# A change to a kernel

A Trainium2 kernel in raw Bass. Each change is traced through the code before it is run; then its result is given, and at the end why.

## The inputs

From the reference program:

~~~python
kernel_name = 'mk_early_fusion_d2_tok_img768_r4_703fcb'
~~~

The reference program's inputs, by name, type and shape:

~~~text
x: float32 [16, 3, 96, 96]
txt: float32 [16, 32, 192]
L0_tok_W: float32 [192, 768]
L0_attn_norm_scale: float32 [192]
L0_attn_norm_bias: float32 [192]
L0_attn_W_attn: float32 [192, 576]
L0_attn_b_attn: float32 [576]
L0_attn_W_proj: float32 [192, 192]
L0_attn_b_proj: float32 [192]
L0_attn_sinks: float32 [12]
L0_attn_rezero: float32 [1]
L0_ffn_Wr: float32 [16, 192]
L0_ffn_W1: float32 [16, 192, 768]
L0_ffn_b1: float32 [16, 768]
L0_ffn_W2: float32 [16, 768, 192]
L0_ffn_b2: float32 [16, 192]
L1_attn_qkv_weight: float32 [576, 192]
L1_attn_qkv_bias: float32 [576]
L1_attn_proj_weight: float32 [192, 192]
L1_attn_proj_bias: float32 [192]
L1_ffn_enc_w: float32 [192, 64]
L1_ffn_enc_b: float32 [64]
L1_ffn_sw_w: float32 [64, 8]
L1_ffn_sw_b: float32 [8]
L1_ffn_w1: float32 [8, 192, 64]
L1_ffn_b1: float32 [8, 64]
L1_ffn_w2: float32 [8, 64, 192]
L1_ffn_b2: float32 [8, 192]
~~~

## The kernel

This version passes the check below. Parts that the changes do not touch are left out, as marked.

~~~python
from contextlib import ExitStack
import concourse.bass as bass
from concourse import mybir
ALU = mybir.AluOpType
ACT = mybir.ActivationFunctionType
F32 = mybir.dt.float32
BF16 = mybir.dt.bfloat16
AX_X = mybir.AxisListType.X
P = 128
B = 16
NPATCH = 36
NTXT = 32
T = NPATCH + NTXT
C = 192
C1 = C - P
HEADS = 12
HD = C // HEADS
# ... lines 18 to 20 left out
PF = 6
# ... lines 22 to 27 stand in the diff
MASKED = -1.0e30
def fusion_kernel(nc, t, out):
    with ExitStack() as ctx:
        def sb(name, shape, dt=F32):
            return ctx.enter_context(nc.sbuf_tensor(name, shape, dt))
        def sem(name):
            return ctx.enter_context(nc.semaphore(name))
        bank = [ctx.enter_context(nc.psum_tensor(f"bank{i}", [P, 512], F32)) for i in range(8)]
        ident = sb("ident", [P, P])
# ... lines 37 to 42 left out
        patches = sb("patches", [P, PF, B // 2, P])
# ... lines 44 to 54 left out
        enc_w0, enc_w1 = sb("enc_w0", [P, R1]), sb("enc_w1", [C1 + 1, R1])
        sw_w = sb("sw_w", [R1 + 1, E1])
        f1_w0, f1_w1 = sb("f1_w0", [P, E1 * R1]), sb("f1_w1", [C1 + 1, E1 * R1])
# ... lines 58 to 64 stand in the diff
        mean, rstd = sb("mean", [T, B]), sb("rstd", [T, B])
        xn = sb("xn", [T, C])
        xT0, xT1 = sb("xT0", [P, T]), sb("xT1", [C1 + 1, T])
# ... lines 68 to 80 left out
        XT0, XT1 = sb("XT0", [P, B * T]), sb("XT1", [C1 + 1, B * T])
        encT = sb("encT", [R1 + 1, T])
        lg = sb("lg", [T, B, E0])
        r1, r2, r3 = (sb(f"route{i}", [T, B, E0]) for i in range(3))
        one_hot1 = sb("one_hot1", [T, B, E1])
        oneT = sb("oneT", [E1, B * T])
# ... lines 87 to 103 stand in the diff
             "filled", "patch_ps", "patch_sb", "stats_done", "sqrt_done", "ln_step", "ln_done", "xn_done", "xT_ps",
# ... lines 105 to 107 left out
        (f_xT_ps, f_xT_sb, f_hadd, f_enc_ps, f_enc_sb, f_log_ps, f_route, f_exp, gate_done,
         f_hid_ps, f_hid_sb, f_y_ps, f_acc, oneT_ps, oneT_sb, oneTc_sb, mask_ps, gm_done, yout_done) = (sem(x) for x in (
# ... lines 110 to 115 stand in the diff
            (qkv_w0[0][:, :], t["qkv0"][0:P]), (qkv_w1[0][0:C1, :], t["qkv0"][P:C]), (qkv_w1[0][C1:C1 + 1, :], t["bqkv0"]),
# ... lines 117 to 119 left out
            (mask_in[:, :], t["mask"]), (sel_in[:, :], t["sel"]),
# ... lines 121 to 127 stand in the diff
            (sw_w[0:R1, :], t["sww"]), (sw_w[R1:R1 + 1, :], t["swb"]),
# ... lines 129 to 155 stand in the diff
        @block.gpsimd
        def _(pool):
            nc.gpsimd.memset(qk[:, :, :], 0.0).then_inc(filled, 1)
            nc.gpsimd.memset(kT[:, :, :, :], 0.0).then_inc(filled, 1)
            nc.gpsimd.memset(v_all[:, :, :, :], 1.0).then_inc(filled, 1)
            nc.gpsimd.memset(xT1[:, :], 1.0).then_inc(filled, 1)
# ... lines 162 to 169 stand in the diff
                    pool.wait_ge(qkT_ps, b)
                nc.gpsimd.tensor_tensor(qk[:, :, 0:HD], rope_a[:, :, :], rope_b[:, :, :],
                                        ALU.add).then_inc(qk_done, 1)
            rope_add(0)
            with pool.Fori(1, B) as b:
                rope_add(b)
# ... lines 176 to 188 stand in the diff
                act.wait_ge(ln_step, 10 * k + 5)
                nc.scalar.activation(lnv[:, 5, :], lnv[:, 4, :], ACT.Sqrt).then_inc(sqrt_done, 1)
            def attention(l):
                base = l * B
                def evac_qk(b):
                    act.wait_ge(qkT_ps, base + b + 1)
                    act.wait_ge(s_ps, base + b)
                    nc.scalar.copy(qT[2 * SLOT:P, :, :], bank[3][2 * SLOT:P, 0:NG * T]).then_inc(q_sb, 1)
# ... lines 197 to 199 left out
                def evac_x(b):
# ... lines 201 to 207 left out
                    else:
                        nc.scalar.copy(xT0[:, :], bank[0][:, 0:T]).then_inc(xT_sb, 1)
# ... lines 210 to 246 left out
                with act.Fori(3, B) as s:
# ... lines 248 to 254 stand in the diff
            sqrt_var(1)
            def keep_x0(b):
                act.wait_ge(xT_ps, B + b + 1)
# ... lines 258 to 283 stand in the diff
            def keep_x1(b):
                act.wait_ge(xT_ps, 3 * B + b + 1)
                act.wait_ge(f_enc_ps, b)
                nc.scalar.copy(XT0[:, bass.ds(b * T, T)], bank[0][:, 0:T]).then_inc(f_xT_sb, 1)
                nc.scalar.copy(XT1[0:C1, bass.ds(b * T, T)], bank[0][0:C1, T:2 * T]).then_inc(f_xT_sb, 1)
                act.wait_ge(f_enc_ps, b + 1)
                act.wait_ge(f_log_ps, B + b)
                nc.scalar.copy(encT[0:R1, :], bank[1][0:R1, 0:T]).then_inc(f_enc_sb, 1)
# ... lines 292 to 307 stand in the diff
                nc.vector.bn_stats(stats[:, b, :], h[:, b, :]).then_inc(stats_done, 1)
            def ln(k, rows):
                dve.wait_ge(stats_done, rows)
                n = 10 * k
                add, sub, mul = ALU.add, ALU.subtract, ALU.mult
                nc.vector.tensor_tensor(lnv[:, 0, :], stats[:, :, 1], stats[:, :, 4], add).then_inc(ln_step, 1)
                nc.vector.tensor_tensor(lnv[:, 1, :], stats[:, :, 1], stats[:, :, 4], sub).then_inc(ln_step, 1)
                nc.vector.tensor_tensor(lnv[:, 3, :], stats[:, :, 2], stats[:, :, 5], add).then_inc(ln_step, 1)
# ... lines 316 to 318 left out
                nc.vector.tensor_scalar(lnv[:, 6, :], lnv[:, 3, :], 1.0 / C, EPS, mul, add).then_inc(ln_done, 1)
                dve.wait_ge(ln_done, 2 * k + 2)
                dve.wait_ge(ln_step, n + 4)
                nc.vector.tensor_tensor(lnv[:, 4, :], lnv[:, 6, :], lnv[:, 2, :], add).then_inc(ln_step, 1)
# ... lines 323 to 327 left out
                nc.vector.tensor_tensor(lnv[:, 2, :], lnv[:, 1, :], lnv[:, 5, :], add).then_inc(ln_step, 1)
# ... lines 329 to 338 left out
            def attention(l):
# ... lines 340 to 350 left out
                def row_max(b):
# ... lines 352 to 362 left out
                    for j in range(2):
                        ins = nc.vector.tensor_tensor(
# ... lines 365 to 393 left out
                def weigh(b):
# ... lines 395 to 405 left out
                    nc.vector.tensor_tensor(o[:, :, :], x[:, :, 0:HD],
                                            rden[:, :].unsqueeze(2).to_broadcast([T, HEADS, HD]),
                                            ALU.mult).then_inc(o_done, 1)
# ... lines 409 to 424 left out
                with dve.Fori(3, B - 1) as s:
                    step(s)
# ... lines 427 to 436 stand in the diff
                dve.wait_ge(patch_ps, i + 1)
# ... lines 438 to 443 left out
            attention(0)
# ... lines 445 to 460 stand in the diff
            dve.wait_ge(f_exp, 1)
            nc.vector.tensor_reduce(rs[1][:, :], r1[:, :, :], AX_X, ALU.add).then_inc(f_route, 1)
            dve.wait_ge(f_route, 3)
            nc.vector.reciprocal(rs[2][:, :], rs[1][:, :]).then_inc(f_route, 1)
# ... lines 465 to 507 stand in the diff
            normalise(0, 3 * B)
            with dve.Fori(1, B) as b:
                normalise(b, 3 * B + b)
# ... lines 511 to 547 stand in the diff
            mm = nc.tensor.matmul
            def product(dst, pairs, last):
                for i, (lhsT, rhs) in enumerate(pairs):
                    ins = mm(dst, lhsT, rhs, start=(i == 0), stop=(i == len(pairs) - 1))
                if last is not None:
                    ins.then_inc(last, 1)
            def turn_x(b, n, frees):
                pe.wait_ge(xn_done, n)
                for free, free_at in frees:
                    if not isinstance(free_at, int) or free_at > 0:
                        pe.wait_ge(free, free_at)
                nc.tensor.transpose(bank[0][:, 0:T], xn[:, 0:P], ident[0:T, 0:T])
                nc.tensor.transpose(bank[0][0:C1, T:2 * T], xn[:, P:C], ident[0:T, 0:T]).then_inc(xT_ps, 1)
            def attention(l):
                base = l * B
                def turn_qk(b):
# ... lines 564 to 569 left out
                    for g in range(2 * NG):
                        ins = nc.tensor.transpose(bank[3][:, g * T:(g + 1) * T],
# ... lines 572 to 574 left out
                def turn_p(b):
                    pe.wait_ge(e_done, base + b + 1)
                    pe.wait_ge(pT_sb, 2 * (base + b))
                    for i in range(HEADS):
                        ins = nc.tensor.transpose(bank[6 + i // 6][0:T, (i % 6) * T:(i % 6 + 1) * T], sc[:, i, :],
# ... lines 580 to 587 left out
                def scores(b):
# ... lines 589 to 592 left out
                    for g, a, z, half in parts:
                        col = (4 * g + a) * T - half * HALF
                        first = (g, a) in ((0, 0), (1, 2))
                        ins = mm(bank[4 + half][0:T, col:col + (z - a) * T], qT[:, g, :],
                                 kT[:, g, a:z, :].rearrange("p h t -> p (h t)"), start=True, stop=(l == 1),
                                 skip_group_check=True)
                        if l == 0:
                            ins = mm(bank[4 + half][0:T, col:col + (z - a) * T], ident16[:, :],
# ... lines 601 to 614 left out
                def values(b):
# ... lines 616 to 618 left out
                    for i in range(HEADS):
                        c = C + i * (HD + 1)
                        ins = mm(bank[2][0:T, c:c + HD + 1], pT[:, i, :], v_all[:, b, i, :], start=True, stop=True)
# ... lines 622 to 642 left out
                with pe.Fori(3, B) as s:
                    step(s)
# ... lines 645 to 651 stand in the diff
                product(bank[i % 2][0:100, 0:C], [(patches[:, c, i, 0:100], w_tok[:, c, :]) for c in range(PF)], patch_ps)
# ... lines 653 to 700 stand in the diff
            def route1(b):
                pe.wait_ge(f_enc_sb, b + 1)
# ... lines 703 to 718 stand in the diff
                    ins = nc.tensor.transpose(bank[g % 2][0:E1, j * T:(j + 1) * T], one_hot1[:, 4 * g + j, :], ident[0:T, 0:T])
                ins.then_inc(oneT_ps, 1)
            pe.wait_ge(oneT_sb, 4)
# ... lines 722 to 728 stand in the diff
                for c in range(RC):
                    pe.wait_ge(gm_done, g * RC + max(c - 1, 0))
                    product(bank[4 + c % 2][:, 0:G4], [(sel16[:, c, :], oneTc16[:, :])], mask_ps)
                pe.wait_ge(gm_done, (g + 1) * RC)
# ... lines 733 to 740 left out
def _layout(inputs):
# ... lines 742 to 765 left out
    ang = np.outer(np.arange(T, dtype=np.float32),
                   (1.0 / np.float32(10000.0) ** (np.arange(0, HD, 2, dtype=np.float32) / HD)).astype(np.float32))
    cos, sin = np.cos(ang).astype(np.float32), np.sin(ang).astype(np.float32)
    d["rope_c"] = f(np.repeat(cos, 2, axis=1))
# ... lines 770 to 776 stand in the diff
# ... lines 777 to 792 left out
~~~

## The check

Each version is built for the chip and then run in the instruction-level simulator with its race detector on. The run must end, and the outputs must be finite and agree with the reference within bounds. A version can fail by a data race, a semaphore race, a deadlock, NaN or inf, wrong values, a read of memory that it has not written, or a refusal by the build. The simulator fills memory that was never written with NaN and refuses most reads of bytes that still belong to an earlier tile.

## Change 1, to the kernel above

~~~diff
--- before.py
+++ after.py
@@ -22,6 +22,15 @@
 E0, F0 = 16, 768
 E1, R1 = 8, 64
 FC = F0 // P
+TOK = B * T
+TOPK = 2
+S = P
+NBLK = (TOPK * TOK + E0 * (S - 1)) // S
+NPICK = TOPK * B
+MAXB = -(-TOK // S)
+ROUND = 12582912.0
+U32 = mybir.dt.uint32
+I32 = mybir.dt.int32
 RC = E1 * R1 // P
 G4 = 4 * T
 EPS = 1e-5
@@ -58,7 +67,6 @@
         f1_w2 = sb("f1_w2", [P, RC, C])
         f1_b2 = sb("f1_b2", [E1, C])
         sel16 = sb("sel16", [E1, RC, P], BF16)
-        expert_no = sb("expert_no", [T, E0])
         h = sb("h", [T, B, C])
         stats = sb("stats", [T, B, 6])
         lnv = sb("lnv", [T, 8, B])
@@ -87,17 +95,53 @@
         oneTc = sb("oneTc", [E1, G4])
         oneTc16 = sb("oneTc16", [E1, G4], BF16)
         rs = [sb(f"rs{i}", [T, B]) for i in range(4)]
-        gate = sb("gate", [T, B, E0])
+        iota = sb("iota", [P, P])
+        tri_in = sb("tri_in", [T, T])
+        tri16, ones16 = sb("tri16", [T, T], BF16), sb("ones16", [T, T], BF16)
+        tick = sb("tick", [1, 1])
+        tok1, pad = sb("tok1", [T, 1]), sb("pad", [P, NBLK])
+        pick = [sb(f"pick{k}", [T, B, E0]) for k in range(TOPK)]
+        gates = sb("gates", [T, TOPK, B])
+        picks16 = sb("picks16", [T, B, E0], BF16)
+        total, run_a, run_b = (sb(x, [T, B, E0]) for x in ("total", "run_a", "run_b"))
+        limits = sb("limits", [T, MAXB])
+        over = sb("over", [T, E0, MAXB])
+        nblk, blk_a, blk_b, first_slot = (sb(x, [T, E0]) for x in ("nblk", "blk_a", "blk_b", "first_slot"))
+        place = sb("place", [T, B, E0])
+        slot, blk_of, in_blk = (sb(x, [T, TOPK, B]) for x in ("slot", "blk_of", "in_blk"))
+        in_hot = sb("in_hot", [T, NPICK, S], BF16)
+        blk_hot = sb("blk_hot", [T, NPICK, NBLK], BF16)
+        named = sb("named", [T, NPICK, 2, NBLK], BF16)
+        passed = sb("passed", [1, NBLK, E0])
+        expert_f = sb("expert_f", [1, NBLK])
+        expert_i = sb("expert_i", [1, NBLK], I32)
+        who = sb("who", [P, 2, NBLK])
+        wt = [sb(f"wt{i}", [P, NBLK]) for i in range(4)]
+        row_in, row_out = sb("row_in", [P, NBLK], U32), sb("row_out", [P, NBLK], U32)
+        idx_in = [sb(f"idx_in{i}", [P, 1], U32) for i in range(2)]
+        idx_out = [sb(f"idx_out{i}", [P, 1], U32) for i in range(2)]
+        xg = [sb(f"xg{i}", [P, C]) for i in range(2)]
+        xs0 = [sb(f"xs0_{i}", [P, S]) for i in range(2)]
+        xs1 = [sb(f"xs1_{i}", [C1 + 1, S]) for i in range(2)]
         w1a = [sb(f"w1a{i}", [P, F0]) for i in range(2)]
         w1b = [sb(f"w1b{i}", [C1 + 1, F0]) for i in range(2)]
         w2a = [sb(f"w2a{i}", [P, FC, C]) for i in range(2)]
-        b2a = [sb(f"b2a{i}", [1, C]) for i in range(2)]
-        ones_row = sb("ones_row", [1, T])
-        hT = [sb(f"hT{i}", [P, FC, G4]) for i in range(2)]
-        gm = sb("gm", [P, RC, G4])
+        b2a = [sb(f"b2a{i}", [P, C]) for i in range(2)]
+        hb = [sb(f"hb{i}", [P, FC, S]) for i in range(2)]
+        ys = [sb(f"ys{i}", [P, C]) for i in range(2)]
+        xn_all = sb("xn_all", [T, B, C])
         yout = sb("yout", [T, B, C])
-        const_in, moe_in0, moe_in1, out_sent = (sem(x) for x in ("const_in", "moe_in0", "moe_in1", "out_sent"))
-        moe_in = [moe_in0, moe_in1]
+        yk = [yout, xn_all]
+        pixels = patches[:, :, :, :].rearrange("p c i n -> p (c i n)")
+        hid, gm = (pixels[:, i * RC * G4:(i + 1) * RC * G4].rearrange("p (c n) -> p c n", c=RC) for i in range(2))
+        const_in, ln_stored, picks_in, out_sent = (sem(x) for x in ("const_in", "ln_stored", "picks_in", "out_sent"))
+        w_in = [sem(f"w_in{i}") for i in range(2)]
+        x_in = [sem(f"x_in{i}") for i in range(2)]
+        y_out = [sem(f"y_out{i}") for i in range(2)]
+        (ln_kept, pick_done, count_ps, sort_step, who_ready, who_ps, rows_ready, idx_set, xg_ps, xs_sb, hid_ps, hid_sb, who_part,
+         blk_ps, ys_done, moe_done) = (sem(x) for x in (
+             "ln_kept", "pick_done", "count_ps", "sort_step", "who_ready", "who_ps", "rows_ready", "idx_set", "xg_ps",
+             "xs_sb", "hid_ps", "hid_sb", "who_part", "blk_ps", "ys_done", "moe_done"))
         (filled, patch_ps, patch_sb, stats_done, sqrt_done, ln_step, ln_done, xn_done, xT_ps, xT_sb, qkv_ps, v_sb,
          rope_mul, qk_done, qkT_ps, q_sb, k_sb, s_ps, top_raw, top_done, s_sub, e_done, sink_done, pT_ps, pT_sb, o_ps,
          den_done, rden_done, o_done, oT_ps, oT_sb, y_ps, h_done) = (sem(x) for x in (
@@ -110,6 +154,8 @@
              "f_xT_ps", "f_xT_sb", "f_hadd", "f_enc_ps", "f_enc_sb", "f_log_ps", "f_route", "f_exp", "gate_done",
              "f_hid_ps", "f_hid_sb", "f_y_ps", "f_acc", "oneT_ps", "oneT_sb", "oneTc_sb", "mask_ps", "gm_done",
              "yout_done"))
+        ln_rows = nc.dram_tensor("ln_rows", (TOK, C), F32, kind="Internal").ap()
+        y_rows = nc.dram_tensor("y_rows", (TOPK * TOK + NBLK * S, C), F32, kind="Internal").ap()
         consts = [
             (w_tok[:, :, :], t["wtokT"]), (patches[:, :, :, :], t["patchT"]), (ident[:, :], t["ident"]),
             (h[NPATCH:T, :, :], t["txt"].rearrange("b n c -> n b c")),
@@ -121,7 +167,8 @@
             (proj_w0[0][:, :], t["proj0"][0:P]), (proj_w1[0][0:C1, :], t["proj0"][P:C]), (proj_w1[0][C1:C1 + 1, :], t["bproj0"]),
             (sinks[:, :], t["sinks"].to_broadcast([T, HEADS])), (rezero[:, :], t["rezero"].to_broadcast([T, 1])),
             (router0[:, :], t["wrT"][0:P]), (router1[:, :], t["wrT"][P:C]),
-            (expert_no[:, :], t["expert_no"].to_broadcast([T, E0])),
+            (iota[:, :], t["iota"].to_broadcast([P, P])), (tri_in[:, :], t["tri"]),
+            (tok1[:, :], t["tok1"]), (pad[:, :], t["pad"]),
             (qkv_w0[1][:, :], t["qkv1"][0:P]), (qkv_w1[1][0:C1, :], t["qkv1"][P:C]), (qkv_w1[1][C1:C1 + 1, :], t["bqkv1"]),
             (proj_w0[1][:, :], t["proj1"][0:P]), (proj_w1[1][0:C1, :], t["proj1"][P:C]), (proj_w1[1][C1:C1 + 1, :], t["bproj1"]),
             (enc_w0[:, :], t["encw"][0:P]), (enc_w1[0:C1, :], t["encw"][P:C]), (enc_w1[C1:C1 + 1, :], t["encb"]),
@@ -129,27 +176,43 @@
             (f1_w0[:, :], t["f1w1"][0:P]), (f1_w1[0:C1, :], t["f1w1"][P:C]), (f1_w1[C1:C1 + 1, :], t["f1b1"]),
             (f1_w2[:, :, :], t["f1w2"].rearrange("(c p) n -> p c n", p=P)), (f1_b2[:, :], t["f1b2"]),
         ]
+        FILLS = 10
         ALL_IN = 16 * len(consts)
+        def blk(m, k):
+            return 2 * m + k, k % 2, m + k // 2 + 1
+        def positive(x):
+            return not isinstance(x, int) or x > 0
         block = ctx.enter_context(nc.Block())
         @block.sync
         def _(sp):
             for dst, src in consts:
                 sp.dma_start(dst, src).then_inc(const_in, 16)
-            def load_expert(p, e, free):
-                if free is not None:
-                    sp.wait_ge(f_y_ps, free)
+            sp.wait_ge(ln_kept, B)
+            sp.dma_start(ln_rows.rearrange("(b t) c -> t b c", b=B), xn_all[:, :, :]).then_inc(ln_stored, 16)
+            def load_weights(m, k):
+                j, p, u = blk(m, k)
+                if positive(j - 1):
+                    sp.wait_ge(blk_ps, j - 1)
+                    sp.wait_ge(ys_done, j - 1)
+                e = sp.value_load(expert_i[0:1, bass.ds(j, 1)], min_val=0, max_val=E0 - 1)
                 w1 = t["w1"][bass.ds(e, 1), :, :].rearrange("o k f -> (o k) f")
                 w2 = t["w2"][bass.ds(e, 1), :, :].rearrange("o (c p) n -> (o p) c n", p=P)
-                sp.dma_start(w1a[p][:, :], w1[0:P]).then_inc(moe_in[p], 16)
-                sp.dma_start(w1b[p][0:C1, :], w1[P:C]).then_inc(moe_in[p], 16)
-                sp.dma_start(w1b[p][C1:C1 + 1, :], t["b1"][bass.ds(e, 1), :]).then_inc(moe_in[p], 16)
-                sp.dma_start(w2a[p][:, :, :], w2).then_inc(moe_in[p], 16)
-                sp.dma_start(b2a[p][:, :], t["b2"][bass.ds(e, 1), :]).then_inc(moe_in[p], 16)
-            load_expert(0, 0, None)
-            load_expert(1, 1, None)
-            with sp.Fori(2, E0 - 1, 2) as e:
-                for p in range(2):
-                    load_expert(p, e + p, B * (e + p - 1))
+                sp.dma_start(w1a[p][:, :], w1[0:P]).then_inc(w_in[p], 16)
+                sp.dma_start(w1b[p][0:C1, :], w1[P:C]).then_inc(w_in[p], 16)
+                sp.dma_start(w1b[p][C1:C1 + 1, :], t["b1"][bass.ds(e, 1), :]).then_inc(w_in[p], 16)
+                sp.dma_start(w2a[p][:, :, :], w2).then_inc(w_in[p], 16)
+                sp.dma_start(b2a[p][:, :], t["b2"][bass.ds(e, 1), :].to_broadcast([P, C])).then_inc(w_in[p], 16)
+            sp.wait_ge(who_ready, 1)
+            load_weights(0, 0)
+            load_weights(0, 1)
+            with sp.Fori(1, NBLK // 2) as m:
+                load_weights(m, 0)
+                load_weights(m, 1)
+            for p in range(2):
+                sp.wait_ge(y_out[p], 16 * (NBLK // 2))
+            for k in range(TOPK):
+                sp.dma_start(yk[k][:, :, :], y_rows[k * TOK:(k + 1) * TOK].rearrange("(b t) c -> t b c", b=B)) \
+                    .then_inc(picks_in, 16)
             sp.wait_ge(yout_done, B)
             sp.dma_start(out.rearrange("b n c -> n b c"), yout[:, :, :]).then_inc(out_sent, 16)
             sp.wait_ge(out_sent, 16)
@@ -162,8 +225,11 @@
             nc.gpsimd.memset(oT1[:, :], 1.0).then_inc(filled, 1)
             nc.gpsimd.memset(XT1[:, :], 1.0).then_inc(filled, 1)
             nc.gpsimd.memset(encT[:, :], 1.0).then_inc(filled, 1)
-            nc.gpsimd.memset(ones_row[:, :], 1.0).then_inc(filled, 1)
-            pool.wait_ge(filled, 8)
+            for p in range(2):
+                nc.gpsimd.memset(xs1[p][:, :], 1.0).then_inc(filled, 1)
+            nc.gpsimd.memset(ones16[:, :], 1.0).then_inc(filled, 1)
+            pool.wait_ge(filled, FILLS)
+            pool.wait_ge(const_in, ALL_IN)
             def rope_add(b):
                 pool.wait_ge(rope_mul, b + 1)
                 if not isinstance(b, int) or b:
@@ -176,13 +242,53 @@
             def add_ln(b):
                 pool.wait_ge(xn_done, B + b + 1)
                 nc.gpsimd.tensor_tensor(h[:, b, :], h[:, b, :], xn[:, :], ALU.add).then_inc(f_hadd, 1)
+                nc.gpsimd.tensor_copy(xn_all[:, b, :], xn[:, :]).then_inc(ln_kept, 1)
             with pool.Fori(0, B) as b:
                 add_ln(b)
-            with pool.Fori(0, B // 4) as g:
+            def take_waits():
+                nc.gpsimd.tensor_tensor(tick[:, :], tok1[0:1, 0:1], tok1[0:1, 0:1], ALU.add)
+            def fetch(m, k, n):
+                j, p, u = blk(m, k)
+                if positive(u - 1):
+                    pool.wait_ge(x_in[p], 16 * (u - 1))
+                    pool.wait_ge(xg_ps, j - 1)
+                pool.wait_ge(rows_ready, 1)
+                nc.gpsimd.tensor_copy(idx_in[p][:, :], row_in[:, bass.ds(j, 1)]).then_inc(idx_set, 1)
+                pool.wait_ge(idx_set, n)
+                pool.wait_ge(ln_stored, 16)
+                take_waits()
+                nc.gpsimd.indirect_dma_start(xg[p][:, :], None, ln_rows,
+                                             bass.IndirectOffsetOnAxis(idx_in[p][:, 0:1], 0)).then_inc(x_in[p], 16)
+            def store(m, k, n):
+                j, p, u = blk(m, k)
+                if positive(u - 1):
+                    pool.wait_ge(y_out[p], 16 * (u - 1))
+                pool.wait_ge(rows_ready, 1)
+                nc.gpsimd.tensor_copy(idx_out[p][:, :], row_out[:, bass.ds(j, 1)]).then_inc(idx_set, 1)
+                pool.wait_ge(idx_set, n)
+                pool.wait_ge(ys_done, j + 1)
+                take_waits()
+                nc.gpsimd.indirect_dma_start(y_rows, bass.IndirectOffsetOnAxis(idx_out[p][:, 0:1], 0), ys[p][:, :],
+                                             None).then_inc(y_out[p], 16)
+            fetch(0, 0, 1)
+            fetch(0, 1, 2)
+            for k in range(2):
+                fetch(0, k + 2, 2 * k + 3)
+                store(0, k, 2 * k + 4)
+            with pool.Fori(1, NBLK // 2 - 1) as m:
+                for k in range(2):
+                    fetch(m, k + 2, 4 * m + 2 * k + 3)
+                    store(m, k, 4 * m + 2 * k + 4)
+            for k in range(2):
+                store(NBLK // 2 - 1, k, 2 * NBLK - 1 + k)
+            def chunk_marks(g):
                 pool.wait_ge(oneT_sb, 4)
-                pool.wait_ge(f_y_ps, E0 * B + 4 * g)
+                pool.wait_ge(f_y_ps, 4 * g) if positive(g) else None
                 nc.gpsimd.tensor_copy(oneTc16[:, :], oneT[:, bass.ds(g * G4, G4)]).then_inc(oneTc_sb, 1)
                 nc.gpsimd.tensor_copy(oneTc[:, :], oneT[:, bass.ds(g * G4, G4)]).then_inc(oneTc_sb, 1)
+            chunk_marks(0)
+            with pool.Fori(1, B // 4) as g:
+                chunk_marks(g)
         @block.scalar
         def _(act):
             def sqrt_var(k):
@@ -248,7 +354,7 @@
                     step(s)
                 for s in range(B, B + 3):
                     step(s)
-            act.wait_ge(filled, 8)
+            act.wait_ge(filled, FILLS)
             act.wait_ge(const_in, ALL_IN)
             sqrt_var(0)
             attention(0)
@@ -258,26 +364,39 @@
                 act.wait_ge(f_log_ps, b)
                 nc.scalar.copy(xT0[:, :], bank[0][:, 0:T]).then_inc(f_xT_sb, 1)
                 nc.scalar.copy(xT1[0:C1, :], bank[0][0:C1, T:2 * T]).then_inc(f_xT_sb, 1)
-                nc.scalar.copy(XT0[:, bass.ds(b * T, T)], bank[0][:, 0:T]).then_inc(f_xT_sb, 1)
-                nc.scalar.copy(XT1[0:C1, bass.ds(b * T, T)], bank[0][0:C1, T:2 * T]).then_inc(f_xT_sb, 1)
             keep_x0(0)
             with act.Fori(1, B) as b:
                 keep_x0(b)
             act.wait_ge(f_route, 2)
             nc.scalar.activation(r1[:, :, :], r1[:, :, :], ACT.Exp).then_inc(f_exp, 1)
-            def gelus(e):
-                for g in range(4):
-                    for c in range(FC):
-                        act.wait_ge(f_hid_ps, (e * 4 + g) * FC + c + 1)
-                        if c == 0:
-                            if g >= 2:
-                                act.wait_ge(f_y_ps, e * B + 4 * (g - 1))
-                            else:
-                                act.wait_ge(f_y_ps, e * B)
-                        nc.scalar.activation(hT[g % 2][:, c, :], bank[c % 4][:, 0:G4], ACT.Gelu).then_inc(f_hid_sb, 1)
-            gelus(0)
-            with act.Fori(1, E0) as e:
-                gelus(e)
+            def keep_block(m, k):
+                j, p, u = blk(m, k)
+                act.wait_ge(xg_ps, j + 1)
+                if positive(j - 1):
+                    act.wait_ge(hid_ps, 2 * (j - 1))
+                nc.scalar.copy(xs0[p][:, :], bank[0][:, 0:S]).then_inc(xs_sb, 1)
+                nc.scalar.copy(xs1[p][0:C1, :], bank[0][0:C1, S:2 * S]).then_inc(xs_sb, 1)
+            def gelu_block(m, k):
+                j, p, u = blk(m, k)
+                if positive(j - 1):
+                    act.wait_ge(blk_ps, j - 1)
+                act.wait_ge(hid_ps, 2 * j + 1)
+                nc.scalar.activation(hb[p][:, 0:4, :].rearrange("p c s -> p (c s)"), bank[1 + 2 * p][:, 0:4 * S],
+                                     ACT.Gelu).then_inc(hid_sb, 1)
+                act.wait_ge(hid_ps, 2 * j + 2)
+                nc.scalar.activation(hb[p][:, 4:6, :].rearrange("p c s -> p (c s)"), bank[2 + 2 * p][:, 0:2 * S],
+                                     ACT.Gelu).then_inc(hid_sb, 1)
+            keep_block(0, 0)
+            keep_block(0, 1)
+            gelu_block(0, 0)
+            for k in range(1, 3):
+                keep_block(0, k + 1)
+                gelu_block(0, k)
+            with act.Fori(1, NBLK // 2 - 1) as m:
+                for k in range(1, 3):
+                    keep_block(m, k + 1)
+                    gelu_block(m, k)
+            gelu_block(NBLK // 2 - 1, 1)
             sqrt_var(2)
             attention(1)
             sqrt_var(3)
@@ -292,16 +411,19 @@
             keep_x1(0)
             with act.Fori(1, B) as b:
                 keep_x1(b)
-            act.wait_ge(f_route, 14)
+            act.wait_ge(f_route, 9)
             nc.scalar.activation(r1[:, :, 0:E1], r1[:, :, 0:E1], ACT.Exp).then_inc(f_exp, 1)
             for g in range(4):
                 act.wait_ge(oneT_ps, g + 1)
                 nc.scalar.copy(oneT[:, g * G4:(g + 1) * G4], bank[g % 2][0:E1, 0:G4]).then_inc(oneT_sb, 1)
-            with act.Fori(0, B // 4) as g:
-                act.wait_ge(f_y_ps, E0 * B + 4 * g)
+            def gelus(g):
+                act.wait_ge(f_y_ps, 4 * g) if positive(g) else None
                 for c in range(RC):
-                    act.wait_ge(f_hid_ps, E0 * 4 * FC + g * RC + c + 1)
-                    nc.scalar.activation(hT[0][:, c, :], bank[c][:, 0:G4], ACT.Gelu).then_inc(f_hid_sb, 1)
+                    act.wait_ge(f_hid_ps, g * RC + c + 1)
+                    nc.scalar.activation(hid[:, c, :], bank[c][:, 0:G4], ACT.Gelu).then_inc(f_hid_sb, 1)
+            gelus(0)
+            with act.Fori(1, B // 4) as g:
+                gelus(g)
         @block.vector
         def _(dve):
             def row_stats(b):
@@ -427,10 +549,11 @@
                 for s in range(B - 1, B + 3):
                     step(s)
             dve.wait_ge(const_in, ALL_IN)
-            dve.wait_ge(filled, 8)
+            dve.wait_ge(filled, FILLS)
             nc.vector.tensor_copy(ident16[:, :], ident[0:T, 0:T])
             nc.vector.tensor_copy(mask16[:, :].rearrange("p (h k) -> p h k", k=T),
                                   mask_in[:, :].unsqueeze(1).to_broadcast([T, 6, T]))
+            nc.vector.tensor_copy(tri16[:, :], tri_in[:, :])
             nc.vector.tensor_copy(sel16[:, :, :].rearrange("p c n -> p (c n)"), sel_in[:, :])
             nc.vector.tensor_scalar(sinks4[:, :], sinks[:, :], 4.0, None, ALU.mult)
             for i in range(B // 2):
@@ -445,16 +568,13 @@
             ln(1, 2 * B)
             normalise(0, B)
             with dve.Fori(1, B) as b:
+                dve.wait_ge(ln_kept, b)
                 dve.wait_ge(f_hadd, b)
                 normalise(b, B + b)
             dve.wait_ge(f_log_ps, B)
-            r = [10 * 1]
-            def seq(ins):
-                r[0] += 1
-                ins.then_inc(f_route, 1)
             bc = lambda x, n: x.unsqueeze(2).to_broadcast([T, B, n])
             logit0 = bank[2][0:T, 0:B * E0].rearrange("p (b e) -> p b e", e=E0)
-            nexp = expert_no[:, :].unsqueeze(1).to_broadcast([T, B, E0])
+            nexp = iota[0:T, 0:E0].unsqueeze(1).to_broadcast([T, B, E0])
             nc.vector.tensor_reduce(rs[0][:, :], logit0, AX_X, ALU.max).then_inc(f_route, 1)
             dve.wait_ge(f_route, 1)
             nc.vector.tensor_tensor(r1[:, :, :], logit0, bc(rs[0][:, :], E0), ALU.subtract).then_inc(f_route, 1)
@@ -465,43 +585,108 @@
             dve.wait_ge(f_route, 4)
             nc.vector.tensor_tensor(r1[:, :, :], r1[:, :, :], bc(rs[2][:, :], E0), ALU.mult).then_inc(f_route, 1)
             cnt = 5
-            for k in range(2):
-                dve.wait_ge(f_route, cnt)
-                nc.vector.tensor_reduce(rs[0][:, :], r1[:, :, :], AX_X, ALU.max).then_inc(f_route, 1)
-                dve.wait_ge(f_route, cnt + 1)
-                nc.vector.tensor_tensor(r2[:, :, :], r1[:, :, :], bc(rs[0][:, :], E0), ALU.is_lt).then_inc(gate_done, 1)
-                dve.wait_ge(gate_done, 4 * k + 1)
-                nc.vector.scalar_tensor_tensor(r3[:, :, :], r2[:, :, :], float(E0), nexp, ALU.mult, ALU.add).then_inc(gate_done, 1)
-                dve.wait_ge(gate_done, 4 * k + 2)
-                nc.vector.tensor_reduce(rs[1][:, :], r3[:, :, :], AX_X, ALU.min).then_inc(gate_done, 1)
-                dve.wait_ge(gate_done, 4 * k + 3)
-                nc.vector.tensor_tensor(r2[:, :, :], nexp, bc(rs[1][:, :], E0), ALU.is_equal).then_inc(gate_done, 1)
-                dve.wait_ge(gate_done, 4 * k + 4)
+            for k in range(TOPK):
+                best = gates[:, k, :]
+                dve.wait_ge(f_route, cnt + k)
+                nc.vector.tensor_reduce(best, r1[:, :, :], AX_X, ALU.max).then_inc(pick_done, 1)
+                dve.wait_ge(pick_done, 5 * k + 1)
+                nc.vector.tensor_tensor(r2[:, :, :], r1[:, :, :], bc(best, E0), ALU.is_lt).then_inc(pick_done, 1)
+                dve.wait_ge(pick_done, 5 * k + 2)
+                nc.vector.scalar_tensor_tensor(r3[:, :, :], r2[:, :, :], float(E0), nexp, ALU.mult, ALU.add).then_inc(pick_done, 1)
+                dve.wait_ge(pick_done, 5 * k + 3)
+                nc.vector.tensor_reduce(rs[1][:, :], r3[:, :, :], AX_X, ALU.min).then_inc(pick_done, 1)
+                dve.wait_ge(pick_done, 5 * k + 4)
+                nc.vector.tensor_tensor(pick[k][:, :, :], nexp, bc(rs[1][:, :], E0), ALU.is_equal).then_inc(pick_done, 1)
+                dve.wait_ge(pick_done, 5 * k + 5)
                 if k == 0:
-                    nc.vector.tensor_tensor(gate[:, :, :], r2[:, :, :], r1[:, :, :], ALU.mult).then_inc(f_route, 1)
-                    nc.vector.scalar_tensor_tensor(r1[:, :, :], r2[:, :, :], -2.0, r1[:, :, :], ALU.mult, ALU.add) \
+                    nc.vector.scalar_tensor_tensor(r1[:, :, :], pick[0][:, :, :], -2.0, r1[:, :, :], ALU.mult, ALU.add) \
                         .then_inc(f_route, 1)
-                    cnt = 8
-                else:
-                    nc.vector.tensor_tensor(r3[:, :, :], r2[:, :, :], r1[:, :, :], ALU.mult).then_inc(f_route, 1)
-                    dve.wait_ge(f_route, cnt + 2)
-                    nc.vector.tensor_tensor(gate[:, :, :], gate[:, :, :], r3[:, :, :], ALU.add).then_inc(f_route, 1)
-            dve.wait_ge(f_route, 11)
+            steps = [0]
+            def link(ins):
+                steps[0] += 1
+                ins.then_inc(sort_step, 1)
+                dve.wait_ge(sort_step, steps[0])
+            tt, ts, stt = nc.vector.tensor_tensor, nc.vector.tensor_scalar, nc.vector.scalar_tensor_tensor
+            tt(picks16[:, :, :], pick[0][:, :, :], pick[1][:, :, :], ALU.add).then_inc(pick_done, 1)
+            dve.wait_ge(count_ps, 1)
+            link(nc.vector.tensor_copy(total[:, :, :], bank[1][0:T, 0:B * E0].rearrange("p (b e) -> p b e", e=E0)))
+            src, dst = total, run_a
+            for d in (1, 2, 4, 8):
+                nc.vector.tensor_copy(dst[:, 0:d, :], src[:, 0:d, :]).then_inc(sort_step, 1)
+                steps[0] += 1
+                link(tt(dst[:, d:B, :], src[:, d:B, :], src[:, 0:B - d, :], ALU.add))
+                src, dst = dst, (run_b if dst is run_a else run_a)
+            running = src
+            link(ts(limits[:, :], iota[0:T, 0:MAXB], float(S), None, ALU.mult))
+            link(tt(over[:, :, :], running[:, B - 1, :].unsqueeze(2).to_broadcast([T, E0, MAXB]),
+                    limits[:, :].unsqueeze(1).to_broadcast([T, E0, MAXB]), ALU.is_gt))
+            link(nc.vector.tensor_reduce(nblk[:, :], over[:, :, :], AX_X, ALU.add))
+            src, dst = nblk, blk_a
+            for d in (1, 2, 4, 8):
+                nc.vector.tensor_copy(dst[:, 0:d], src[:, 0:d]).then_inc(sort_step, 1)
+                steps[0] += 1
+                link(tt(dst[:, d:E0], src[:, d:E0], src[:, 0:E0 - d], ALU.add))
+                src, dst = dst, (blk_b if dst is blk_a else blk_a)
+            blk_end = src
+            link(tt(passed[:, :, :], blk_end[0:1, :].unsqueeze(1).to_broadcast([1, NBLK, E0]),
+                    iota[0:1, 0:NBLK].unsqueeze(2).to_broadcast([1, NBLK, E0]), ALU.is_le))
+            link(nc.vector.tensor_reduce(expert_f[:, :], passed[:, :, :], AX_X, ALU.add))
+            ts(expert_i[:, :], expert_f[:, :], float(E0 - 1), None, ALU.min).then_inc(who_ready, 1)
+            link(tt(first_slot[:, :], blk_end[:, :], nblk[:, :], ALU.subtract))
+            link(ts(first_slot[:, :], first_slot[:, :], float(S), None, ALU.mult))
+            link(tt(place[:, :, :], bank[0][0:T, 0:B * E0].rearrange("p (b e) -> p b e", e=E0), running[:, :, :], ALU.add))
+            link(tt(place[:, :, :], place[:, :, :], total[:, :, :], ALU.subtract))
+            link(tt(place[:, :, :], place[:, :, :], first_slot[:, :].unsqueeze(1).to_broadcast([T, B, E0]), ALU.add))
+            for k in range(TOPK):
+                link(tt(r2[:, :, :], pick[k][:, :, :], place[:, :, :], ALU.mult))
+                link(nc.vector.tensor_reduce(slot[:, k, :], r2[:, :, :], AX_X, ALU.add))
+            link(ts(blk_of[:, :, :], slot[:, :, :], 1.0 / S, -(S - 1) / (2.0 * S), ALU.mult, ALU.add))
+            link(ts(blk_of[:, :, :], blk_of[:, :, :], ROUND, -ROUND, ALU.add, ALU.add))
+            link(stt(in_blk[:, :, :], blk_of[:, :, :], -float(S), slot[:, :, :], ALU.mult, ALU.add))
+            flat = lambda x, n: x[:, :, :].rearrange("p k b -> p (k b)").unsqueeze(2).to_broadcast([T, NPICK, n])
+            link(tt(blk_hot[:, :, :], flat(blk_of, NBLK), iota[0:T, 0:NBLK].unsqueeze(1).to_broadcast([T, NPICK, NBLK]),
+                    ALU.is_equal))
+            link(ts(named[:, :, 0, :], blk_hot[:, :, :], tok1[:, 0:1], None, ALU.mult))
+            link(tt(named[:, :, 1, :], blk_hot[:, :, :], iota[0:T, 0:NPICK].unsqueeze(2).to_broadcast([T, NPICK, NBLK]),
+                    ALU.mult))
+            tt(in_hot[:, :, :], flat(in_blk, S), iota[0:T, :].unsqueeze(1).to_broadcast([T, NPICK, S]),
+               ALU.is_equal).then_inc(who_ready, 1)
+            dve.wait_ge(who_ps, 1)
+            link(nc.vector.tensor_copy(who[:, :, :], bank[2][:, 0:2 * NBLK].rearrange("p (x j) -> p x j", x=2)))
+            link(stt(wt[0][:, :], who[:, 1, :], float(T), who[:, 0, :], ALU.mult, ALU.add))
+            link(ts(wt[1][:, :], wt[0][:, :], float(TOK), -float(TOK), ALU.is_gt, ALU.mult))
+            link(tt(wt[1][:, :], wt[1][:, :], wt[0][:, :], ALU.add))
+            link(ts(wt[1][:, :], wt[1][:, :], -1.0, 0.0, ALU.add, ALU.max))
+            link(nc.vector.tensor_copy(row_in[:, :], wt[1][:, :]))
+            link(ts(wt[2][:, :], who[:, 0, :], 0.0, None, ALU.is_gt))
+            link(stt(wt[3][:, :], wt[0][:, :], -1.0, pad[:, :], ALU.add, ALU.subtract))
+            link(tt(wt[3][:, :], wt[3][:, :], wt[2][:, :], ALU.mult))
+            link(tt(wt[3][:, :], wt[3][:, :], pad[:, :], ALU.add))
+            nc.vector.tensor_copy(row_out[:, :], wt[3][:, :]).then_inc(rows_ready, 1)
+            def finish_block(m, k):
+                j, p, u = blk(m, k)
+                if positive(u - 1):
+                    dve.wait_ge(y_out[p], 16 * (u - 1))
+                dve.wait_ge(w_in[p], 80 * u)
+                dve.wait_ge(blk_ps, j + 1)
+                nc.vector.tensor_tensor(ys[p][:, :], bank[5 + p][:, 0:C], b2a[p][:, :], ALU.add).then_inc(ys_done, 1)
+            finish_block(0, 0)
+            finish_block(0, 1)
+            with dve.Fori(1, NBLK // 2) as m:
+                finish_block(m, 0)
+                finish_block(m, 1)
+            dve.wait_ge(picks_in, 16 * TOPK)
             dve.wait_ge(f_hadd, B)
-            def add_expert(e):
-                for b in range(B):
-                    dve.wait_ge(f_y_ps, e * B + b + 1)
-                    if b == 0:
-                        dve.wait_ge(f_acc, e * B)
-                    nc.vector.scalar_tensor_tensor(h[:, b, :], bank[4 + b % 4][0:T, 0:C],
-                                                   gate[:, b, bass.ds(e, 1)], h[:, b, :], ALU.mult,
-                                                   ALU.add).then_inc(f_acc, 1)
-            add_expert(0)
-            with dve.Fori(1, E0) as e:
-                add_expert(e)
-            dve.wait_ge(f_acc, E0 * B)
-            for b in range(B):
+            def add_picks(b):
+                for k in range(TOPK):
+                    if k:
+                        dve.wait_ge(moe_done, 2 * b + 1)
+                    nc.vector.scalar_tensor_tensor(h[:, b, :], yk[k][:, b, :], gates[:, k, bass.ds(b, 1)], h[:, b, :],
+                                                   ALU.mult, ALU.add).then_inc(moe_done, 1)
+                dve.wait_ge(moe_done, 2 * b + 2)
                 row_stats(b)
+            with dve.Fori(0, B) as b:
+                add_picks(b)
             ln(2, 3 * B)
             attention(1)
             ln(3, 4 * B)
@@ -511,37 +696,38 @@
             dve.wait_ge(f_log_ps, 2 * B)
             logit1 = bank[2][0:T, 0:B * E1].rearrange("p (b e) -> p b e", e=E1)
             q1, q2, q3 = (x[:, :, 0:E1] for x in (r1, r2, r3))
-            nexp1 = expert_no[:, 0:E1].unsqueeze(1).to_broadcast([T, B, E1])
+            nexp1 = iota[0:T, 0:E1].unsqueeze(1).to_broadcast([T, B, E1])
             nc.vector.tensor_reduce(rs[0][:, :], logit1, AX_X, ALU.max).then_inc(f_route, 1)
-            dve.wait_ge(f_route, 12)
+            dve.wait_ge(f_route, 7)
             nc.vector.tensor_tensor(q2, logit1, bc(rs[0][:, :], E1), ALU.is_lt).then_inc(f_route, 1)
             nc.vector.tensor_tensor(q1, logit1, bc(rs[0][:, :], E1), ALU.subtract).then_inc(f_route, 1)
-            dve.wait_ge(f_route, 14)
+            dve.wait_ge(f_route, 9)
             nc.vector.scalar_tensor_tensor(q3, q2, float(E0), nexp1, ALU.mult, ALU.add).then_inc(f_route, 1)
-            dve.wait_ge(f_route, 15)
+            dve.wait_ge(f_route, 10)
             nc.vector.tensor_reduce(rs[1][:, :], q3, AX_X, ALU.min).then_inc(f_route, 1)
-            dve.wait_ge(f_route, 16)
+            dve.wait_ge(f_route, 11)
             nc.vector.tensor_tensor(one_hot1[:, :, :], nexp1, bc(rs[1][:, :], E1), ALU.is_equal).then_inc(f_route, 1)
             dve.wait_ge(f_exp, 2)
             nc.vector.tensor_reduce(rs[2][:, :], q1, AX_X, ALU.add).then_inc(f_route, 1)
-            dve.wait_ge(f_route, 18)
+            dve.wait_ge(f_route, 13)
             nc.vector.reciprocal(rs[3][:, :], rs[2][:, :]).then_inc(f_route, 1)
-            dve.wait_ge(f_route, 19)
+            dve.wait_ge(f_route, 14)
             def weighted(g):
                 for c in range(RC):
-                    dve.wait_ge(f_hid_sb, E0 * 4 * FC + g * RC + c + 1)
+                    dve.wait_ge(f_hid_sb, g * RC + c + 1)
                     dve.wait_ge(mask_ps, g * RC + c + 1)
-                    if c == 0:
-                        dve.wait_ge(f_y_ps, E0 * B + 4 * g)
-                    nc.vector.tensor_tensor(gm[:, c, :], hT[0][:, c, :], bank[4 + c % 2][:, 0:G4],
+                    if c == 0 and positive(g):
+                        dve.wait_ge(f_y_ps, 4 * g)
+                    nc.vector.tensor_tensor(gm[:, c, :], hid[:, c, :], bank[4 + c % 2][:, 0:G4],
                                             ALU.mult).then_inc(gm_done, 1)
                 for j in range(4):
-                    dve.wait_ge(f_y_ps, E0 * B + 4 * g + j + 1)
+                    dve.wait_ge(f_y_ps, 4 * g + j + 1)
                     b = 4 * g + j
                     nc.vector.scalar_tensor_tensor(yout[:, b, :], bank[6 + j % 2][0:T, 0:C],
                                                    rs[3][:, bass.ds(b, 1)], h[:, b, :], ALU.mult,
                                                    ALU.add).then_inc(yout_done, 1)
-            with dve.Fori(0, B // 4) as g:
+            weighted(0)
+            with dve.Fori(1, B // 4) as g:
                 weighted(g)
         @block.tensor
         def _(pe):
@@ -645,7 +831,7 @@
                 for s in range(B, B + 3):
                     step(s)
             pe.wait_ge(const_in, ALL_IN)
-            pe.wait_ge(filled, 8)
+            pe.wait_ge(filled, FILLS)
             for i in range(B // 2):
                 if i >= 2:
                     pe.wait_ge(patch_sb, i - 1)
@@ -653,48 +839,69 @@
             pe.wait_ge(patch_sb, B // 2)
             attention(0)
             def route0(b):
-                pe.wait_ge(f_xT_sb, 4 * (b + 1))
+                pe.wait_ge(f_xT_sb, 2 * (b + 1))
                 product(bank[2][0:T, bass.ds(b * E0, E0)], [(xT0[:, :], router0[:, :]), (xT1[0:C1, :], router1[:, :])], f_log_ps)
             turn_x(0, B + 1, [(h_done, B)])
             with pe.Fori(1, B) as b:
                 route0(b - 1)
-                turn_x(b, B + b + 1, [(f_xT_sb, 4 * b)])
+                turn_x(b, B + b + 1, [(f_xT_sb, 2 * b)])
             route0(B - 1)
-            pe.wait_ge(f_xT_sb, 4 * B)
-            pe.wait_ge(f_route, 2)
-            def hidden(p, e, g):
+            pe.wait_ge(pick_done, 11)
+            pe.wait_ge(f_xT_sb, 2 * B)
+            picks = picks16[:, :, :].rearrange("p b e -> p (b e)")
+            product(bank[0][0:T, 0:B * E0], [(tri16[:, :], picks)], None)
+            product(bank[1][0:T, 0:B * E0], [(ones16[:, :], picks)], count_ps)
+            pe.wait_ge(who_ready, 2)
+            names = named[:, :, :, :].rearrange("p i x j -> p i (x j)")
+            mm(bank[2][:, 0:2 * NBLK], in_hot[:, 0, :], names[:, 0, :], start=True, stop=False, skip_group_check=True)
+            with pe.Fori(1, NPICK) as i:
+                mm(bank[2][:, 0:2 * NBLK], in_hot[:, bass.ds(i, 1), :].rearrange("p o s -> p (o s)"),
+                   names[:, bass.ds(i, 1), :].rearrange("p o s -> p (o s)"), start=False, stop=True,
+                   skip_group_check=True).then_inc(who_part, 1)
+            pe.wait_ge(who_part, NPICK - 1)
+            pe.nop().then_inc(who_ps, 1)
+            def turn_block(m, k):
+                j, p, u = blk(m, k)
+                pe.wait_ge(x_in[p], 16 * u)
+                if positive(j):
+                    pe.wait_ge(xs_sb, 2 * j)
+                nc.tensor.transpose(bank[0][:, 0:S], xg[p][:, 0:P], ident[:, :])
+                nc.tensor.transpose(bank[0][0:C1, S:2 * S], xg[p][:, P:C], ident[:, :]).then_inc(xg_ps, 1)
+            def hidden_block(m, k):
+                j, p, u = blk(m, k)
+                pe.wait_ge(w_in[p], 80 * u)
+                pe.wait_ge(xs_sb, 2 * j + 2)
+                if positive(j - 1):
+                    pe.wait_ge(hid_sb, 2 * (j - 1))
                 for c in range(FC):
-                    n = (e * 4 + g) * FC + c
-                    back = 3 if c >= 4 else 1 if c < 2 else 5
-                    if not isinstance(n, int) or n >= FC or c >= 4:
-                        pe.wait_ge(f_hid_sb, n - back)
-                    cols = slice(g * G4, (g + 1) * G4)
-                    product(bank[c % 4][:, 0:G4], [(w1a[p][:, c * P:(c + 1) * P], XT0[:, cols]),
-                                                   (w1b[p][:, c * P:(c + 1) * P], XT1[:, cols])], f_hid_ps)
-            def down(p, e, g):
-                pe.wait_ge(f_hid_sb, (e * 4 + g + 1) * FC)
-                for j in range(4):
-                    if not (isinstance(e, int) and e == 0 and g == 0):
-                        pe.wait_ge(f_acc, e * B + 4 * (g - 1) + j + 1)
-                    product(bank[4 + j][0:T, 0:C],
-                            [(hT[g % 2][:, c, j * T:(j + 1) * T], w2a[p][:, c, :]) for c in range(FC)]
-                            + [(ones_row[:, :], b2a[p][:, :])], f_y_ps)
-            def expert(p, e, n):
-                pe.wait_ge(moe_in[p], n)
-                hidden(p, e, 0)
-                for g in range(1, 4):
-                    hidden(p, e, g)
-                    down(p, e, g - 1)
-                down(p, e, 3)
-            expert(0, 0, 80)
-            expert(1, 1, 80)
-            with pe.Fori(2, E0 - 1, 2) as e:
-                for p in range(2):
-                    expert(p, e + p, 40 * (e + 2))
-            pe.wait_ge(f_acc, E0 * B)
+                    cols = slice(c * P, (c + 1) * P)
+                    product(bank[1 + 2 * p + c // 4][:, (c % 4) * S:(c % 4 + 1) * S],
+                            [(w1a[p][:, cols], xs0[p][:, :]), (w1b[p][:, cols], xs1[p][:, :])],
+                            hid_ps if c in (3, FC - 1) else None)
+            def down_block(m, k):
+                j, p, u = blk(m, k)
+                pe.wait_ge(hid_sb, 2 * j + 2)
+                if positive(j - 1):
+                    pe.wait_ge(ys_done, j - 1)
+                product(bank[5 + p][:, 0:C], [(hb[p][:, c, :], w2a[p][:, c, :]) for c in range(FC)], blk_ps)
+            turn_block(0, 0)
+            turn_block(0, 1)
+            hidden_block(0, 0)
+            for k in range(1, 3):
+                turn_block(0, k + 1)
+                hidden_block(0, k)
+                down_block(0, k - 1)
+            with pe.Fori(1, NBLK // 2 - 1) as m:
+                for k in range(1, 3):
+                    turn_block(m, k + 1)
+                    hidden_block(m, k)
+                    down_block(m, k - 1)
+            hidden_block(NBLK // 2 - 1, 1)
+            down_block(NBLK // 2 - 1, 0)
+            down_block(NBLK // 2 - 1, 1)
             attention(1)
             def encode(b):
-                pe.wait_ge(f_xT_sb, 4 * B + 2 * (b + 1))
+                pe.wait_ge(f_xT_sb, 2 * B + 2 * (b + 1))
                 pe.wait_ge(f_enc_sb, b) if not isinstance(b, int) or b else None
                 cols = bass.ds(b * T, T)
                 product(bank[1][0:R1, 0:T], [(enc_w0[:, :], XT0[:, cols]), (enc_w1[:, :], XT1[:, cols])], f_enc_ps)
@@ -703,16 +910,16 @@
                 product(bank[2][0:T, bass.ds(b * E1, E1)], [(encT[:, :], sw_w[:, :])], f_log_ps)
             turn_x(0, 3 * B + 1, [(h_done, 2 * B)])
             encode(0)
-            turn_x(1, 3 * B + 2, [(f_xT_sb, 4 * B + 2)])
+            turn_x(1, 3 * B + 2, [(f_xT_sb, 2 * B + 2)])
             route1(0)
             with pe.Fori(2, B) as b:
                 encode(b - 1)
-                turn_x(b, 3 * B + b + 1, [(f_xT_sb, 4 * B + 2 * b)])
+                turn_x(b, 3 * B + b + 1, [(f_xT_sb, 2 * B + 2 * b)])
                 route1(b - 1)
             encode(B - 1)
             route1(B - 1)
             for g in range(4):
-                pe.wait_ge(f_route, 17)
+                pe.wait_ge(f_route, 12)
                 if g >= 2:
                     pe.wait_ge(oneT_sb, g - 1)
                 for j in range(4):
@@ -722,7 +929,7 @@
             def dense(g):
                 cols = bass.ds(g * G4, G4)
                 for c in range(RC):
-                    pe.wait_ge(f_hid_sb, E0 * 4 * FC + g * RC)
+                    pe.wait_ge(f_hid_sb, g * RC)
                     product(bank[c][:, 0:G4], [(f1_w0[:, c * P:(c + 1) * P], XT0[:, cols]),
                                                (f1_w1[:, c * P:(c + 1) * P], XT1[:, cols])], f_hid_ps)
                 pe.wait_ge(oneTc_sb, 2 * (g + 1))
@@ -770,7 +977,10 @@
     d["rope_s"] = f(np.stack([-sin, sin], axis=-1).reshape(T, HD))
     d["ident"] = np.eye(P, dtype=np.float32)
     d["mask"] = np.triu(np.full((T, T), MASKED, np.float32), 1)
-    d["expert_no"] = np.arange(E0, dtype=np.float32).reshape(1, -1)
+    d["iota"] = np.arange(P, dtype=np.float32).reshape(1, -1)
+    d["tri"] = np.triu(np.ones((T, T), np.float32), 1)
+    d["tok1"] = np.arange(1, T + 1, dtype=np.float32).reshape(-1, 1)
+    d["pad"] = f(TOPK * TOK + np.arange(NBLK * S, dtype=np.float32).reshape(NBLK, S).T)
     sel = np.zeros((E1, RC * P), np.float32)
     for e in range(E1):
         sel[e, e * R1:(e + 1) * R1] = 1.0
~~~

### Trace

1. Diff in order.
- Constants: TOK=1088, NBLK=(2176+16·127)//128=32, NPICK=32, MAXB=9.
- SBUF: `expert_no`, `gate`, `ones_row`, `hT`, old `gm` leave. Sort buffers, `xg`, `xs0/xs1`, `hb`, `ys`, `xn_all` enter. `hid/gm` become views of `patches`. `yk=[yout, xn_all]`.
- Semaphores: `w_in`, `x_in`, `y_out`, `ln_kept`, `pick_done`, and others. DRAM: `ln_rows`, `y_rows`.
- Sync: weights per block by `value_load`, final pick loads. Pool: FILLS=10, `fetch`/`store`, `chunk_marks`.
- Scalar: `keep_x0` halves, `keep_block`, `gelu_block`. Vector: sort, `finish_block`, `add_picks`. Tensor: counts, names, `turn/hidden/down_block`. Dense-layer counts rebased. Layout: `iota`, `tri`, `tok1`, `pad`.

2. Fills. The old 8 were qk, kT, v_all, xT1, oT1, XT1, encT, ones_row. Dropping one and adding xs1 twice and ones16 gives 10. This matches FILLS.

3. Space. New buffers add about 50,460 bytes per partition (xn_all 12,288, in_hot 8,192, hb 6,144, named 4,096). About 18,770 go. The total needs left-out allocations and cannot be formed. Views: 2·4·272=2176 of 6144 floats in `patches`, whose PE reads ended before attention 0.

4. Routing counts. `pick_done` gets 5 per k, then picks16 makes 11, which PE awaits. f_route: 5, then 6 from k=0, and k=1 waits 6. Layer 1: max 7, two more 9 (ACT waits 9), 10, 11, one_hot1 12 (PE waits 12), 13, 14. All agree. Pick 1 is a different expert because pick 0 has 2 subtracted from a probability.

5. Sort arithmetic. `tri` is 1 for k<m, so bank 0 holds the exclusive count over partitions. bank 1 holds totals. Scans alternate run_a, run_b, run_a, run_b, and `total` survives. `nblk` counts limits 0..1024 below the expert's count, a ceiling with 9 limits for at most 1088. Sum of ceilings is at most 32. For slot=128q+r, the rounded value lies between q−0.496 and q+0.496, so rounding gives q. In bf16, tok1 ≤68 and i ≤31 are exact. wt0=i·68+t+1=k·1088+b·68+t+1. row_in subtracts 1088 for k=1, then 1, then clamps at 0. row_out is wt0−1 for a taken slot, else pad from 2176 to 6271. y_rows has 2176+4096 rows. In bounds.

6. Can the names accumulation lose its sum? The first `mm` has start=True on bank 2, the 31 others start=False on the same columns. The Trainium skill page on PSUM says such matmuls add where bits are set. who_part reaches 31, then the nop increments who_ps after a wait on actual completions. Closed.

7. Banks before blocks. Counts enter bank 0 after `f_xT_sb` 2B, when ACT has read it. Bank 2 is reused after who_ready 2, behind the logit reads. `turn_block(0,0)` needs x_in, hence rows_ready, hence DVE's reads of banks 0, 1 and 2 are over.

8. Pool counts. fetch 1, 2; then 3, 4, 5, 6; m=1 gives 7..10; m=14 ends at 62; the tail is 63, 64. Fetches end at j=31. fetch j waits x_in[p]≥16(u−1) and xg_ps≥j−1, so both idx_in and xg are free. idx_out waits y_out. Is `tick` rewritten unordered? Each rewrite follows a wait on idx_set n, raised by a later Pool copy than the previous tick; all are on partition 0 of one core. Ordered.

9. Blocks on PE and ACT. PE: turn 0, turn 1, hidden 0, turn 2, hidden 1, down 0, turn 3, hidden 2, down 1; m=14 ends at turn 31, hidden 30, down 29; the tail is hidden 31, down 30, 31. ACT: keep 0, 1, gelu 0, keep 2, gelu 1, keep 3, gelu 2, tail gelu 31. turn j waits xs_sb 2j, hidden j waits hid_sb 2(j−1) on banks 1+2p and 2+2p, down j waits ys_done j−1 on bank 5+p. Two-back overwrite of xs waits hid_ps 2(j−1), of hb waits blk_ps j−1. Each count equals completion of j−2.

10. Is there a cycle? turn 3 needs fetch 3, behind store 0, which needs ys_done 1, from down 0, which is ahead of turn 3 and needs gelu 0, ahead of keep 2. hidden 2 needs weights 2, which need blk_ps 1 and ys_done 1: down 0 precedes it. turn 4 needs fetch 4 behind store 1, from down 1, which precedes it. finish 2 needs y_out[0] 16 from store 0. No cycle.

11. Weights. Five DMAs give 80 per use. The next set on p starts after blk_ps and ys_done reach j−1, so no 80u wait can be met by the next set. `expert_i` is written before who_ready 1.

12. Could stores in flight on y_rows collide? store j+1 does not wait on y_out of the other parity. The DMA page of the Trainium skill warns against repeated destination rows within one scatter and gives no order between DMAs. Rows here are unique across all blocks: each token pick once, each pad row once. No byte is written twice. Whether a checker sees exact rows is not shown.

13. Final loads. SP waits both y_out at 256=16·16. xn_all was last read by the ln_rows store, which Pool awaited through ln_stored before any scatter. Rows 0..2175 are all written. `add_picks` waits picks_in 32 and orders its two updates by moe_done. xn: normalise waits ln_kept b as well as f_hadd b.

14. Dense layer. f_y_ps, f_hid_ps and f_hid_sb now start at zero, and the rebased waits (4g, g·RC) agree in ACT, DVE, Pool and PE. f_xT_sb: 2B from route 0, then 2B+2(b+1). The tail of `dense` is left out. `hid` is rewritten at f_y_ps 4g, after gm was consumed.

15. Weighing. No wrong count, cycle or unwritten read emerged. The riskiest new access is the overlapping indirect scatter into y_rows, closed by the unique rows from `row_out` and `pad`. A smaller doubt is the unformed space total. The forecast is a pass.

Verdict before the run: it passes the check (chance of passing: 77 in 100).

### Result

The version passed the check.

## Why change 1 passed

A near version failed with a data race:

~~~text
RaceCondition: Single-core race (core 0)
WRITE(y_rows) without proper synchronization with prior op WRITE(y_rows) that updates y_out1 to 240, but this WRITE only waited on y_out1 >= 224. Both are SDMA packets (numbered per (queue, engine) ring, over the whole run, in the order their producers registered them): prior is packet #61 on SWDGE queue 0 (qPoolDynamic) engine 0; current is packet #62 on SWDGE queue 0 (qPoolDynamic) engine 0: same ring (engine 0), but no packet from #61 up to (not including) #62 carries DMB or WB, and a bit on the later packet itself orders nothing before it. Remedy: DMB or WB on the earlier packet (or one be [cut]
[cut]
~~~

From that version to this one:

~~~diff
--- before.py
+++ after.py
@@ -100,6 +100,5 @@
         tri16, ones16 = sb("tri16", [T, T], BF16), sb("ones16", [T, T], BF16)
         tick = sb("tick", [1, 1])
-        tok1, pad = sb("tok1", [T, 1]), sb("pad", [P, 1])
-        pad1 = sb("pad1", [P, 1])
+        tok1, pad = sb("tok1", [T, 1]), sb("pad", [P, NBLK])
         pick = [sb(f"pick{k}", [T, B, E0]) for k in range(TOPK)]
         gates = sb("gates", [T, TOPK, B])
@@ -157,5 +156,5 @@
              "yout_done"))
         ln_rows = nc.dram_tensor("ln_rows", (TOK, C), F32, kind="Internal").ap()
-        y_rows = nc.dram_tensor("y_rows", (TOPK * TOK + S, C), F32, kind="Internal").ap()
+        y_rows = nc.dram_tensor("y_rows", (TOPK * TOK + NBLK * S, C), F32, kind="Internal").ap()
         consts = [
             (w_tok[:, :, :], t["wtokT"]), (patches[:, :, :, :], t["patchT"]), (ident[:, :], t["ident"]),
@@ -661,8 +660,7 @@
             link(nc.vector.tensor_copy(row_in[:, :], wt[1][:, :]))
             link(ts(wt[2][:, :], who[:, 0, :], 0.0, None, ALU.is_gt))
-            link(ts(pad1[:, :], pad[:, :], 1.0, None, ALU.add))
-            link(ts(wt[3][:, :], wt[0][:, :], pad1[:, 0:1], None, ALU.subtract))
+            link(stt(wt[3][:, :], wt[0][:, :], -1.0, pad[:, :], ALU.add, ALU.subtract))
             link(tt(wt[3][:, :], wt[3][:, :], wt[2][:, :], ALU.mult))
-            link(ts(wt[3][:, :], wt[3][:, :], pad[:, 0:1], None, ALU.add))
+            link(tt(wt[3][:, :], wt[3][:, :], pad[:, :], ALU.add))
             nc.vector.tensor_copy(row_out[:, :], wt[3][:, :]).then_inc(rows_ready, 1)
             def finish_block(m, k):
@@ -983,5 +981,5 @@
     d["tri"] = np.triu(np.ones((T, T), np.float32), 1)
     d["tok1"] = np.arange(1, T + 1, dtype=np.float32).reshape(-1, 1)
-    d["pad"] = (TOPK * TOK + np.arange(P, dtype=np.float32)).reshape(-1, 1)
+    d["pad"] = f(TOPK * TOK + np.arange(NBLK * S, dtype=np.float32).reshape(NBLK, S).T)
     sel = np.zeros((E1, RC * P), np.float32)
     for e in range(E1):
~~~

The place most likely to break is the scatter in `store`. In the two tail stores, blocks 30 and 31, its only wait tied to an earlier scatter is on its own parity, `pool.wait_ge(y_out[p], 16 * (u - 1))`, so the scatter of the block just before may still be in flight.

What keeps this right is that the two scatters share no row. A taken slot gets `wt0 - 1`, one per token and pick (0 to 2175). An empty slot gets its own `pad[p, j]` = 2176 + 128j + p, at most 6271, and `y_rows` has 2176 + 4096 = 6272 rows.

In the near version `pad` was `[P, 1]`, so an empty slot on partition p went to row 2176 + p in every block. The message's prior write raises `y_out1` to 240: block 29 (u = 15), whose store itself waited for 224. The current write is likely block 30's: it waits on `y_out0`, and Pool's last wait on `y_out1` was that 224. The differing lines change only the pad rows and the size of `y_rows`; no wait was added.

The deciding rule is in the Trainium skill's DMA page: the writes of two DMAs through one engine or queue are not ordered by that, and a completion wait orders them. The message says the same of two packets on one ring. Pad rows are never read back; the final loads take rows 0 to 2175.

On a chip. No chip run of this version is shown, and a pass in the simulator leaves that open.

The trace in hindsight. Step 12 decided it: it saw that `store j+1 does not wait on y_out of the other parity` and closed this by unique rows, with step 5 supplying 2176 to 6271 and the 6272-row tensor. The recounts hold: 10 fills, 50,460 bytes added and 18,768 removed, idx_set up to 64, 31 increments of `who_part`, and 256 on each `y_out`. The pass settles the open doubt of step 12, since the checker accepts in-flight scatters to disjoint rows, and the space total of step 3, which rested on left-out allocations. Step 14 rested in part on the left-out tail of `dense`.

To carry over. When indirect scatters are double-buffered with one completion semaphore per buffer, check that neighbouring blocks never name the same destination row, filler rows for empty slots included, because the wait on a buffer's own semaphore alone does not order the two scatters.
